# A change to a kernel

A Trainium2 kernel in Tile. Each change is traced through the code before it is run; then its result is given, and at the end why.

## The inputs

From the reference program:

~~~python
kernel_name = 'mk_xattn_seq_d4_seqx_r4_6c2546'
~~~

The reference program's inputs, by name, type and shape:

~~~text
x: float32 [16, 128, 256]
ctx_1024: float32 [16, 128, 256]
mask_BxS2_ik1: int32 [16, 128]
mask_1x1xSxS2_fk1: float32 [1, 1, 128, 128]
mask_Bx1x1xS2_fk0: float32 [16, 1, 1, 128]
mask_SxS_bk1: bool [128, 128]
L0_xattn_Wq: float32 [256, 256]
L0_xattn_Wk: float32 [256, 256]
L0_xattn_Wv: float32 [256, 256]
L0_xattn_Wo: float32 [256, 256]
L0_xattn_W1: float32 [256, 1024]
L0_xattn_b1: float32 [1024]
L0_xattn_W2: float32 [1024, 256]
L0_xattn_b2: float32 [256]
L0_xattn_ln1_g: float32 [256]
L0_xattn_ln1_b: float32 [256]
L0_xattn_ln2_g: float32 [256]
L0_xattn_ln2_b: float32 [256]
L1_xattn_ln1_g: float32 [256]
L1_xattn_ln1_b: float32 [256]
L1_xattn_ln2_g: float32 [256]
L1_xattn_ln2_b: float32 [256]
L1_xattn_ln3_g: float32 [256]
L1_xattn_ln3_b: float32 [256]
L1_xattn_a1_wq: float32 [256, 256]
L1_xattn_a1_wk: float32 [256, 256]
L1_xattn_a1_wv: float32 [256, 256]
L1_xattn_a1_wo: float32 [256, 256]
L1_xattn_a1_bo: float32 [256]
L1_xattn_a2_wq: float32 [256, 256]
L1_xattn_a2_wk: float32 [256, 256]
L1_xattn_a2_wv: float32 [256, 256]
L1_xattn_a2_wo: float32 [256, 256]
L1_xattn_a2_bo: float32 [256]
L1_xattn_ff_w1: float32 [256, 2048]
L1_xattn_ff_b1: float32 [2048]
L1_xattn_ff_w2: float32 [1024, 256]
L1_xattn_ff_b2: float32 [256]
L1_xattn_d_q1: float32 [1]
L1_xattn_d_k1: float32 [1]
L1_xattn_d_v1: float32 [1]
L1_xattn_d_w1: float32 [1]
L1_xattn_d_q2: float32 [1]
L1_xattn_d_k2: float32 [1]
L1_xattn_d_v2: float32 [1]
L1_xattn_d_w2: float32 [1]
L2_xattn_mha1_wq: float32 [256, 256]
L2_xattn_mha1_bq: float32 [256]
L2_xattn_mha1_wk: float32 [256, 256]
L2_xattn_mha1_bk: float32 [256]
L2_xattn_mha1_wv: float32 [256, 256]
L2_xattn_mha1_bv: float32 [256]
L2_xattn_mha1_wo: float32 [256, 256]
L2_xattn_mha1_bo: float32 [256]
L2_xattn_mha2_wq: float32 [256, 256]
L2_xattn_mha2_bq: float32 [256]
L2_xattn_mha2_wk: float32 [256, 256]
L2_xattn_mha2_bk: float32 [256]
L2_xattn_mha2_wv: float32 [256, 256]
L2_xattn_mha2_bv: float32 [256]
L2_xattn_mha2_wo: float32 [256, 256]
L2_xattn_mha2_bo: float32 [256]
L2_xattn_ffn_w1: float32 [256, 1024]
L2_xattn_ffn_b1: float32 [1024]
L2_xattn_ffn_w2: float32 [1024, 256]
L2_xattn_ffn_b2: float32 [256]
L2_xattn_ln1_g: float32 [256]
L2_xattn_ln1_b: float32 [256]
L2_xattn_ln2_g: float32 [256]
L2_xattn_ln2_b: float32 [256]
L2_xattn_ln3_g: float32 [256]
L2_xattn_ln3_b: float32 [256]
L3_xattn_ca_qw: float32 [256, 256]
L3_xattn_ca_qb: float32 [256]
L3_xattn_ca_kw: float32 [256, 256]
L3_xattn_ca_kb: float32 [256]
L3_xattn_ca_vw: float32 [256, 256]
L3_xattn_ca_vb: float32 [256]
L3_xattn_ca_ow: float32 [256, 256]
L3_xattn_ca_ob: float32 [256]
L3_xattn_sa_qw: float32 [256, 256]
L3_xattn_sa_qb: float32 [256]
L3_xattn_sa_kw: float32 [256, 256]
L3_xattn_sa_kb: float32 [256]
L3_xattn_sa_vw: float32 [256, 256]
L3_xattn_sa_vb: float32 [256]
L3_xattn_sa_ow: float32 [256, 256]
L3_xattn_sa_ob: float32 [256]
L3_xattn_w1: float32 [256, 1024]
L3_xattn_b1: float32 [1024]
L3_xattn_w2: float32 [1024, 256]
L3_xattn_b2: float32 [256]
L3_xattn_ln1_g: float32 [256]
L3_xattn_ln1_b: float32 [256]
L3_xattn_ln2_g: float32 [256]
L3_xattn_ln2_b: float32 [256]
L3_xattn_ln3_g: float32 [256]
L3_xattn_ln3_b: float32 [256]
~~~

## The kernel

This version passes the check below.

~~~python
from contextlib import ExitStack
import concourse.bass as bass
import concourse.tile as tile
from concourse import mybir
from concourse.masks import make_identity
from concourse._compat import with_exitstack
F32 = mybir.dt.float32
BF16 = mybir.dt.bfloat16
I32 = mybir.dt.int32
U8 = mybir.dt.uint8
AF = mybir.ActivationFunctionType
ALU = mybir.AluOpType
AX = mybir.AxisListType
P = 128
B, S, D, H, DH, FF = 16, 128, 256, 16, 16, 1024
GB = 4
NG = B // GB
NT = GB * S
MAGIC = 12582912.0
OFFSET = 13
NEG = -3.0e38
COLS = [
    ("L0_xattn_b1", 8),
    ("L1_xattn_ln1_g", 2), ("L1_xattn_ln1_b", 2), ("L1_xattn_ln2_g", 2), ("L1_xattn_ln2_b", 2),
    ("L1_xattn_ln3_g", 2), ("L1_xattn_ln3_b", 2), ("L1_xattn_ff_b1", 16),
    ("L2_xattn_mha1_bq", 2), ("L2_xattn_mha1_bk", 2), ("L2_xattn_mha2_bq", 2), ("L2_xattn_mha2_bk", 2),
    ("L2_xattn_ffn_b1", 8),
    ("L3_xattn_ca_qb", 2), ("L3_xattn_ca_kb", 2), ("L3_xattn_sa_qb", 2), ("L3_xattn_sa_kb", 2),
    ("L3_xattn_b1", 8),
    ("L3_xattn_ln1_g", 2), ("L3_xattn_ln1_b", 2), ("L3_xattn_ln2_g", 2), ("L3_xattn_ln2_b", 2),
    ("L3_xattn_ln3_g", 2), ("L3_xattn_ln3_b", 2),
]
ROWS = [
    "L0_xattn_ln1_g", "L0_xattn_ln1_b", "L0_xattn_b2", "L0_xattn_ln2_g", "L0_xattn_ln2_b",
    "L1_xattn_a1_bo", "L1_xattn_a2_bo", "L1_xattn_ff_b2",
    "L2_xattn_mha1_bv", "L2_xattn_mha1_bo", "L2_xattn_ln1_g", "L2_xattn_ln1_b",
    "L2_xattn_mha2_bv", "L2_xattn_mha2_bo", "L2_xattn_ln2_g", "L2_xattn_ln2_b",
    "L2_xattn_ffn_b2", "L2_xattn_ln3_g", "L2_xattn_ln3_b",
    "L3_xattn_ca_vb", "L3_xattn_ca_ob", "L3_xattn_sa_vb", "L3_xattn_sa_ob", "L3_xattn_b2",
]
DELTAS = ["L1_xattn_d_q1", "L1_xattn_d_k1", "L1_xattn_d_v1", "L1_xattn_d_w1",
          "L1_xattn_d_q2", "L1_xattn_d_k2", "L1_xattn_d_v2", "L1_xattn_d_w2"]
SQUARE = [
    ["L0_xattn_Wq", "L0_xattn_Wk", "L0_xattn_Wv", "L0_xattn_Wo"],
    [f"L1_xattn_a{i}_w{c}" for i in (1, 2) for c in "qkvo"],
    [f"L2_xattn_mha{i}_w{c}" for i in (1, 2) for c in "qkvo"],
    [f"L3_xattn_{a}_{c}w" for a in ("ca", "sa") for c in "qkvo"],
]
WIDE = [["L0_xattn_W1", "L0_xattn_W2"], ["L1_xattn_ff_w1", "L1_xattn_ff_w2"],
        ["L2_xattn_ffn_w1", "L2_xattn_ffn_w2"], ["L3_xattn_w1", "L3_xattn_w2"]]
WEIGHTS = [n for layer in range(4) for n in SQUARE[layer] + WIDE[layer]]
@with_exitstack
def decoder_stack_kernel(ctx: ExitStack, tc: tile.TileContext, a: dict, out: bass.AP):
    nc = tc.nc
    const = ctx.enter_context(tc.tile_pool(name="const", bufs=1))
    keep = ctx.enter_context(tc.tile_pool(name="keep", bufs=1))
    wpool = ctx.enter_context(tc.tile_pool(name="wpool", bufs=1))
    rowp = ctx.enter_context(tc.tile_pool(name="rowp", bufs=12))
    work = ctx.enter_context(tc.tile_pool(name="work", bufs=2))
    small = ctx.enter_context(tc.tile_pool(name="small", bufs=4))
    ps_s = ctx.enter_context(tc.tile_pool(name="ps_s", bufs=2, space=bass.MemoryType.PSUM))
    ps_w = ctx.enter_context(tc.tile_pool(name="ps_w", bufs=4, space=bass.MemoryType.PSUM))
    def psum(shape, dtype=F32):
        return ps_w.tile(shape, dtype, tag="w", name="psw")
    xs, ctxs = [], []
    for g in range(NG):
        x_g = keep.tile([P, GB, D], F32, tag=f"x{g}", name=f"x{g}")
        nc.sync.dma_start(out=x_g, in_=a["x"][g * GB : (g + 1) * GB].rearrange("b p d -> p b d"))
        xs.append(x_g)
    ident = const.tile([P, P], F32, tag="ident", name="ident")
    make_identity(nc, ident)
    ident_b = const.tile([P, P], BF16, tag="identb", name="ident_b")
    nc.vector.tensor_copy(ident_b, ident)
    eps = {}
    for v in (1e-5, 1e-6):
        eps[v] = const.tile([P, 1], F32, tag=f"eps{v}", name="eps")
        nc.gpsimd.memset(eps[v], v)
    parity = const.tile([P, 2], F32, tag="parity", name="parity")
    nc.sync.dma_start(out=parity, in_=a["parity"])
    n_cols = sum(n for _, n in COLS)
    cols_sb = const.tile([P, n_cols], F32, tag="cols", name="cols_sb")
    nc.sync.dma_start(out=cols_sb, in_=a["cols"])
    col, at = {}, 0
    for name, n in COLS:
        col[name] = cols_sb[:, at : at + n]
        at += n
    tokmask = const.tile([P, B], I32, tag="tokmask", name="tokmask")
    nc.sync.dma_start(out=tokmask, in_=a["tokmask"])
    keep8 = const.tile([P, B], F32, tag="keep8", name="keep8")
    nc.vector.tensor_scalar(keep8, tokmask, 0.0, 0.125, ALU.not_equal, ALU.mult)
    squares, wides = {}, {}
    def load_weights(layer):
        for n in SQUARE[layer]:
            squares[n] = wpool.tile([P, 2, D], F32, tag="sq", name=n, bufs=10)
            nc.sync.dma_start(out=squares[n], in_=a[n].rearrange("(k p) m -> p k m", p=P))
        w1, w2 = WIDE[layer]
        parts = []
        for i in range(a[w1].shape[1] // FF):
            t = wpool.tile([P, 2, FF], F32, tag="w1", name=f"{w1}_{i}", bufs=3)
            nc.sync.dma_start(out=t, in_=a[w1][:, i * FF : (i + 1) * FF].rearrange("(k p) m -> p k m", p=P))
            parts.append(t)
        wides[w1] = parts
        wides[w2] = wpool.tile([P, FF // P, D], F32, tag="w2", name=w2, bufs=2)
        nc.sync.dma_start(out=wides[w2], in_=a[w2].rearrange("(k p) m -> p k m", p=P))
    rows = {}
    def load_rows(layer):
        for i, n in enumerate(ROWS):
            if n.startswith(f"L{layer}_"):
                rows[n] = rowp.tile([P, D], F32, tag="row", name=n)
                nc.sync.dma_start(out=rows[n], in_=a["rows"][i : i + 1].partition_broadcast(P))
    def transposed(src, evacuate=None, pool=work, tag="g4", name="tT"):
        t = pool.tile([P, 2, NT], F32, tag=tag, name=name, **({"bufs": 10} if tag == "g4" else {}))
        for c in range(2):
            ps = psum([P, NT])
            for j in range(GB):
                nc.tensor.transpose(ps[:, j * S : (j + 1) * S], src[:, j, c * P : (c + 1) * P], ident)
            if evacuate is None:
                nc.scalar.copy(t[:, c, :], ps)
            else:
                evacuate(t[:, c, :], ps, c)
        return t
    def features_first(w, t, m):
        ps = psum([P, NT])
        for k in range(2):
            nc.tensor.matmul(ps, lhsT=w[:, k, m * P : (m + 1) * P], rhs=t[:, k, :], start=(k == 0), stop=(k == 1))
        return ps
    def tokens_first(w, t, j0, nk=2, lhs=None):
        ps = psum([P, 2, D])
        for jj in range(2):
            j = j0 + jj
            for k in range(nk):
                lhsT = t[:, k, j * S : (j + 1) * S] if lhs is None else lhs(k, j)
                nc.tensor.matmul(ps[:, jj, :], lhsT=lhsT, rhs=w[:, k, :], start=(k == 0), stop=(k == nk - 1))
        return ps
    def normalized(x_g, e):
        st = small.tile([P, GB, 6], F32, tag="st", name="st")
        mv = small.tile([P, GB, 2], F32, tag="mv", name="mv")
        for j in range(GB):
            nc.vector.bn_stats(st[:, j, :], x_g[:, j, :])
            nc.vector.bn_aggr(mv[:, j, :], st[:, j, :])
        std = small.tile([P, GB], F32, tag="std", name="std")
        nc.scalar.activation(std, mv[:, :, 1], AF.Sqrt, bias=eps[e])
        rstd = small.tile([P, GB], F32, tag="rstd", name="rstd")
        nc.vector.reciprocal(rstd, std)
        xh = work.tile([P, GB, D], F32, tag="g4", name="xh", bufs=10)
        for j in range(GB):
            nc.vector.tensor_scalar(
                xh[:, j, :], x_g[:, j, :], mv[:, j, 0:1], rstd[:, j : j + 1], ALU.subtract, ALU.mult
            )
        return xh
    def add_row(x_g, name):
        nc.gpsimd.tensor_tensor(x_g, x_g, rows[name].unsqueeze(1).to_broadcast([P, GB, D]), ALU.add)
    def post_norm(x_g, e, gain, bias):
        xh = normalized(x_g, e)
        nc.gpsimd.tensor_tensor(xh, xh, rows[gain].unsqueeze(1).to_broadcast([P, GB, D]), ALU.mult)
        nc.gpsimd.tensor_tensor(x_g, xh, rows[bias].unsqueeze(1).to_broadcast([P, GB, D]), ALU.add)
    def pre_norm_T(x_g, e, gain, bias):
        xh = normalized(x_g, e)
        def evacuate(dst, ps, c):
            nc.scalar.activation(
                dst, ps, AF.Identity, bias=col[bias][:, c : c + 1], scale=col[gain][:, c : c + 1]
            )
        return transposed(xh, evacuate)
    def add_to(x_g, ps, j0):
        nc.vector.tensor_tensor(x_g[:, j0 : j0 + 2, :], ps, x_g[:, j0 : j0 + 2, :], ALU.add)
    def ffn(x_g, t, layer, b1, func):
        w1, w2 = WIDE[layer]
        hs = []
        for f in range(FF // P):
            if f % 2 == 0:
                hs.append(work.tile([P, 2, NT], F32, tag="g4", name="ffh", bufs=10))
            dst = hs[-1][:, f % 2, :]
            if layer == 1:
                gate = work.tile([P, NT], F32, tag="y", name="gate", bufs=4)
                pg = features_first(wides[w1][1], t, f)
                nc.scalar.activation(gate, pg, AF.Gelu, bias=col[b1][:, 8 + f : 9 + f])
                pa = features_first(wides[w1][0], t, f)
                nc.vector.scalar_tensor_tensor(dst, pa, col[b1][:, f : f + 1], gate, ALU.add, ALU.mult)
            else:
                ps = features_first(wides[w1][0], t, f)
                nc.scalar.activation(dst, ps, func, bias=col[b1][:, f : f + 1])
            yield
        for j0 in (0, 2):
            ps = tokens_first(
                wides[w2], None, j0, nk=FF // P,
                lhs=lambda k, j: hs[k // 2][:, k % 2, j * S : (j + 1) * S],
            )
            add_to(x_g, ps, j0)
            yield
    def heads_of(half):
        return [8 * c + 2 * (2 * half + sl) + i for sl in range(2) for c in range(2) for i in range(2)]
    def scores(qT, kz, j, half):
        ps = ps_s.tile([P, 2, 512], F32, tag="s", name="pss")
        for c in range(2):
            for sl in range(2):
                r = slice(32 * (2 * half + sl), 32 * (2 * half + sl) + 32)
                nc.tensor.matmul(
                    ps[:, sl, c * 256 : (c + 1) * 256].rearrange("p (i k) -> p i k", i=2),
                    lhsT=qT[r, c, j * S : (j + 1) * S],
                    rhs=kz[r, c, :, j * S : (j + 1) * S],
                    start=True,
                    stop=True,
                )
        return ps.rearrange("p s (n k) -> p (s n) k", k=S)
    def wide(v):
        return v.unsqueeze(2).to_broadcast([P, 8, S])
    def attention(x_g, soft, out_of, wo, qT, kz, dtype, v_of, dv):
        steps = [(j, half) for j in range(GB) for half in range(2)]
        probs, o_ps = {}, {}
        oT = work.tile([P, 2, NT], F32, tag="g4", name="oT", bufs=10)
        for n in range(len(steps) + 1):
            if n < len(steps):
                j, half = steps[n]
                probs[n] = soft(scores(qT, kz, j, half), j, half)
            yield
            if n == 0:
                continue
            j, half = steps[n - 1]
            e = probs.pop(n - 1)
            eT = work.tile([P, 8, S], dtype, tag="L", name="eT", bufs=5)
            per = 4 if dtype == F32 else 8
            for q0 in range(0, 8, per):
                pt = psum([P, per, S], dtype)
                for q in range(per):
                    nc.tensor.transpose(pt[:, q, :], e[:, q0 + q, :], ident if dtype == F32 else ident_b)
                nc.scalar.copy(eT[:, q0 : q0 + per, :], pt)
            if half == 0:
                o_ps[j] = psum([P, H, dv])
            for q, h in enumerate(heads_of(half)):
                nc.tensor.matmul(o_ps[j][:, h, :], lhsT=eT[:, q, :], rhs=v_of(j, h), start=True, stop=True)
            if half == 1:
                o = work.tile([P, D], F32, tag="o", name="o")
                out_of(o, o_ps.pop(j), j)
                pt = psum([P, 2, S])
                for c in range(2):
                    nc.tensor.transpose(pt[:, c, :], o[:, c * P : (c + 1) * P], ident)
                nc.scalar.copy(oT[:, :, j * S : (j + 1) * S], pt)
                if j % 2 == 1:
                    add_to(x_g, tokens_first(wo, oT, j - 1), j - 1)
    def feature_attention(g):
        x_g, cT = xs[g], ctxs[g]
        wq, wk, wv, wo = (squares[n] for n in SQUARE[0])
        xT = transposed(x_g)
        q = work.tile([P, GB, DH, H], F32, tag="g4", name="q0", bufs=10)
        k = work.tile([P, GB, DH, H], F32, tag="g4", name="k0", bufs=10)
        v = work.tile([P, GB, H, DH], F32, tag="g4", name="v0", bufs=10)
        for j0 in (0, 2):
            pq = tokens_first(wq, xT, j0)
            for jj in range(2):
                b = g * GB + j0 + jj
                nc.scalar.activation(
                    q[:, j0 + jj], pq[:, jj, :].rearrange("p (h d) -> p d h", d=DH), AF.Copy,
                    scale=keep8[:, b : b + 1],
                )
            pk = tokens_first(wk, cT, j0)
            for jj in range(2):
                nc.scalar.copy(k[:, j0 + jj], pk[:, jj, :].rearrange("p (h d) -> p d h", d=DH))
            pv = tokens_first(wv, cT, j0)
            nc.scalar.copy(v[:, j0 : j0 + 2].rearrange("p j h d -> p (j h d)"), pv.rearrange("p j f -> p (j f)"))
        def contracted(dst, left, right):
            for j in range(GB):
                for d0 in range(0, DH, 4):
                    prod = work.tile([P, 4, 16, 16], F32, tag="L", name="prod", bufs=5)
                    eng = nc.gpsimd if (d0 // 4) % 2 else nc.vector
                    eng.tensor_tensor(
                        prod,
                        left[:, j, d0 : d0 + 4, :].unsqueeze(2).to_broadcast([P, 4, 16, 16]),
                        right[:, j].unsqueeze(1).to_broadcast([P, 4, 16, 16]),
                        ALU.mult,
                    )
                    nc.vector.tensor_reduce(
                        dst[:, j, d0 : d0 + 4, :].rearrange("p d m -> p (d m)"),
                        prod.rearrange("p d m n -> p (d m) n"), AX.X, ALU.add,
                    )
                yield
        e = work.tile([P, GB, DH, DH], F32, tag="g4", name="e0", bufs=10)
        yield from contracted(e, q, k)
        rows_of_e = e.rearrange("p j d m -> p (j d) m")
        m = small.tile([P, GB * DH], F32, tag="m0", name="m0", bufs=2)
        nc.vector.tensor_reduce(m, rows_of_e, AX.X, ALU.max)
        spread = lambda t: t.unsqueeze(2).to_broadcast([P, GB * DH, DH])
        nc.vector.tensor_tensor(rows_of_e, rows_of_e, spread(m), ALU.subtract)
        nc.scalar.activation(rows_of_e, rows_of_e, AF.Exp)
        s = small.tile([P, GB * DH], F32, tag="s0", name="s0", bufs=2)
        nc.vector.tensor_reduce(s, rows_of_e, AX.X, ALU.add)
        nc.vector.reciprocal(s, s)
        o = work.tile([P, GB, DH, H], F32, tag="g4", name="o0", bufs=10)
        yield from contracted(o, e, v)
        rows_of_o = o.rearrange("p j d h -> p (j d) h")
        nc.vector.tensor_tensor(rows_of_o, rows_of_o, spread(s), ALU.mult)
        oT = transposed(o.rearrange("p j d h -> p j (d h)"))
        for j0 in (0, 2):
            add_to(x_g, tokens_first(wo, oT, j0), j0)
    dl = const.tile([P, 8], F32, tag="dl", name="dl")
    rdl = const.tile([P, 8], F32, tag="rdl", name="rdl")
    sgn = const.tile([P, 2], F32, tag="sgn", name="sgn")
    sc = const.tile([P, 2], F32, tag="sc", name="sc")
    dwv = const.tile([P, 2], F32, tag="dwv", name="dwv")
    def prepare_deltas():
        nc.sync.dma_start(out=dl, in_=a["deltas"].partition_broadcast(P))
        nc.vector.reciprocal(rdl, dl)
        d = dl.rearrange("p (i n) -> p i n", n=4)
        nc.vector.tensor_tensor(sc, d[:, :, 0], d[:, :, 1], ALU.mult)
        nc.vector.tensor_scalar(sgn, sc, 0.0, 2.0, ALU.is_ge, ALU.mult)
        nc.vector.tensor_scalar(sgn, sgn, -1.0, None, ALU.add)
        nc.vector.tensor_tensor(sc, sc, sgn, ALU.mult)
        nc.vector.tensor_scalar(sc, sc, 0.25, None, ALU.mult)
        nc.vector.tensor_tensor(dwv, d[:, :, 2], d[:, :, 3], ALU.mult)
    def quantized_attention(g, i, hT, kvT, ws):
        wq, wk, wv, wo = ws
        delta = lambda n: rdl[:, 4 * i + n : 4 * i + n + 1]
        one = lambda t: t[:, i : i + 1]
        def rounded(ps, n):
            y = work.tile([P, NT], F32, tag="y", name="y", bufs=4)
            nc.vector.tensor_scalar(y, ps, delta(n), MAGIC, ALU.mult, ALU.add)
            nc.vector.tensor_scalar(y, y, MAGIC - 128.0, MAGIC + 127.0, ALU.max, ALU.min)
            return y
        qkv = work.tile([P, 8 * NT], BF16, tag="kz", name="qkv")
        qT = qkv[:, 0 : 2 * NT].rearrange("p (c t) -> p c t", c=2)
        kz = qkv[:, 2 * NT : 6 * NT].rearrange("p (c i t) -> p c i t", c=2, i=2)
        v = qkv[:, 6 * NT : 8 * NT].rearrange("p (j f) -> p j f", j=GB)
        for c in range(2):
            y = rounded(features_first(wq, hT, c), 0)
            nc.gpsimd.tensor_scalar(qT[:, c, :], y, -MAGIC, one(sgn), ALU.add, ALU.mult)
            y = rounded(features_first(wk, kvT, c), 1)
            for par in range(2):
                nc.gpsimd.tensor_scalar(kz[:, c, par, :], y, -MAGIC, parity[:, par : par + 1], ALU.add, ALU.mult)
        for j0 in (0, 2):
            y = rounded(tokens_first(wv, kvT, j0).rearrange("p j f -> p (j f)"), 2)
            nc.gpsimd.tensor_scalar(
                v[:, j0 : j0 + 2, :].rearrange("p j f -> p (j f)"), y, -MAGIC, 1.0, ALU.add, ALU.mult
            )
        def soft(ps, j, half):
            m = small.tile([P, 8], F32, tag="m", name="m")
            nc.vector.tensor_reduce(m, ps, AX.X, ALU.max)
            e = work.tile([P, 8, S], F32, tag="L", name="e", bufs=5)
            nc.vector.tensor_tensor(e, ps, wide(m), ALU.subtract)
            nc.scalar.activation(e, e, AF.Exp, scale=one(sc))
            r = small.tile([P, 8], F32, tag="r", name="r")
            nc.vector.tensor_reduce(r, e, AX.X, ALU.add)
            nc.vector.reciprocal(r, r)
            nc.vector.tensor_scalar(r, r, delta(3), 0.0, ALU.mult, ALU.max)
            nc.gpsimd.tensor_tensor(e, e, wide(r), ALU.mult)
            nc.vector.tensor_scalar(e, e, MAGIC, MAGIC + 255.0, ALU.add, ALU.min)
            eb = work.tile([P, 8, S], BF16, tag="y", name="eb", bufs=4)
            nc.vector.tensor_scalar(eb, e, -MAGIC, None, ALU.add)
            return eb
        def out_of(o, ps, j):
            nc.scalar.activation(o, ps.rearrange("p h d -> p (h d)"), AF.Copy, scale=one(dwv))
        yield from attention(xs[g], soft, out_of, wo, qT, kz, BF16, lambda j, h: v[:, j, h * DH : (h + 1) * DH], DH)
    def bias_columns(bq, bk):
        t = const.tile([P, 6], F32, tag=f"bias_{bq}", name="bias_qk")
        nc.vector.tensor_scalar(t[:, 0:2], col[bq], 0.25, None, ALU.mult)
        for par in range(2):
            nc.vector.tensor_scalar(
                t[:, 2 + 2 * par : 4 + 2 * par], col[bk], parity[:, par : par + 1], None, ALU.mult
            )
        return t
    def plain_attention(g, qxT, kvT, ws, biases, bv, mask=None, may_be_empty=False):
        wq, wk, wv, wo = ws
        qT = work.tile([P, 2, NT], F32, tag="g4", name="qT", bufs=10)
        kz = work.tile([P, 2, 2, NT], F32, tag="kz", name="kz")
        for c in range(2):
            ps = features_first(wq, qxT, c)
            nc.scalar.activation(qT[:, c, :], ps, AF.Identity, bias=biases[:, c : c + 1], scale=0.25)
            ps = features_first(wk, kvT, c)
            for par in range(2):
                nc.scalar.activation(
                    kz[:, c, par, :], ps, AF.Identity,
                    bias=biases[:, 2 + 2 * par + c : 3 + 2 * par + c], scale=parity[:, par : par + 1],
                )
        v = work.tile([P, GB, H, DH + 1], F32, tag="va", name="va")
        nc.gpsimd.memset(v[:, :, :, DH : DH + 1], 1.0)
        for j0 in (0, 2):
            ps = tokens_first(wv, kvT, j0)
            for jj in range(2):
                nc.vector.tensor_tensor(
                    v[:, j0 + jj, :, 0:DH], ps[:, jj, :].rearrange("p (h d) -> p h d", d=DH),
                    rows[bv].rearrange("p (h d) -> p h d", d=DH), ALU.add,
                )
        alive = {}
        def soft(ps, j, half):
            e = work.tile([P, 8, S], F32, tag="L", name="e", bufs=5)
            src = ps
            if mask is not None:
                nc.vector.tensor_tensor(e, ps, mask(j).unsqueeze(1).to_broadcast([P, 8, S]), ALU.add)
                src = e
            m = small.tile([P, 8], F32, tag="m", name="m")
            nc.vector.tensor_reduce(m, src, AX.X, ALU.max)
            if may_be_empty:
                if half == 0:
                    alive[j] = small.tile([P, H], F32, tag="alive", name="alive")
                nc.vector.tensor_scalar(
                    alive[j].rearrange("p (c s i) -> p s c i", c=2, i=2)[:, 2 * half : 2 * half + 2],
                    m.rearrange("p (s c i) -> p s c i", c=2, i=2), NEG / 2, None, ALU.is_gt,
                )
            nc.vector.tensor_tensor(e, src, wide(m), ALU.subtract)
            nc.scalar.activation(e, e, AF.Exp)
            return e
        def out_of(o, ps, j):
            r = small.tile([P, H], F32, tag="rs", name="rs")
            if may_be_empty:
                ok = alive.pop(j)
                nc.vector.tensor_tensor(r, ps[:, :, DH], ok, ALU.mult)
                nc.vector.reciprocal(r, r)
                nc.vector.tensor_tensor(r, r, ok, ALU.mult)
            else:
                nc.vector.reciprocal(r, ps[:, :, DH])
            nc.vector.tensor_tensor(
                o.rearrange("p (h d) -> p h d", d=DH), ps[:, :, 0:DH],
                r.unsqueeze(2).to_broadcast([P, H, DH]), ALU.mult,
            )
        yield from attention(xs[g], soft, out_of, wo, qT, kz, F32, lambda j, h: v[:, j, h, :], DH + 1)
    load_weights(0)
    load_rows(0)
    for g in range(NG):
        c_g = work.tile([P, GB, D], F32, tag="g4", name="c_g", bufs=10)
        nc.sync.dma_start(out=c_g, in_=a["ctx_1024"][g * GB : (g + 1) * GB].rearrange("b p d -> p b d"))
        ctxs.append(transposed(c_g, pool=keep, tag=f"cT{g}", name=f"cT{g}"))
    load_weights(1)
    load_rows(1)
    prepare_deltas()
    m1 = const.tile([P, S], F32, tag="m1", name="m1")
    nc.sync.dma_start(out=m1, in_=a["mask_1x1xSxS2_fk1"])
    nc.vector.tensor_scalar(m1, m1, -1.0e9, None, ALU.mult)
    m3u = const.tile([P, S // 4], I32, tag="m3u", name="m3u")
    nc.sync.dma_start(out=m3u, in_=a["mask_SxS_bk1"])
    m3 = const.tile([P, S], F32, tag="m3", name="m3")
    nc.vector.tensor_scalar(m3, m3u.bitcast(U8), NEG, None, ALU.mult)
    bias_qk = {
        n: bias_columns(*n)
        for n in [
            ("L2_xattn_mha1_bq", "L2_xattn_mha1_bk"), ("L2_xattn_mha2_bq", "L2_xattn_mha2_bk"),
            ("L3_xattn_ca_qb", "L3_xattn_ca_kb"), ("L3_xattn_sa_qb", "L3_xattn_sa_kb"),
        ]
    }
    def layer0(g):
        x_g = xs[g]
        yield from feature_attention(g)
        post_norm(x_g, 1e-5, "L0_xattn_ln1_g", "L0_xattn_ln1_b")
        t = transposed(x_g)
        add_row(x_g, "L0_xattn_b2")
        yield from ffn(x_g, t, 0, "L0_xattn_b1", AF.Relu)
        post_norm(x_g, 1e-5, "L0_xattn_ln2_g", "L0_xattn_ln2_b")
    def layer1(g):
        x_g, sq = xs[g], [squares[n] for n in SQUARE[1]]
        hT = pre_norm_T(x_g, 1e-5, "L1_xattn_ln1_g", "L1_xattn_ln1_b")
        add_row(x_g, "L1_xattn_a1_bo")
        yield from quantized_attention(g, 0, hT, hT, sq[:4])
        hT = pre_norm_T(x_g, 1e-5, "L1_xattn_ln2_g", "L1_xattn_ln2_b")
        add_row(x_g, "L1_xattn_a2_bo")
        yield from quantized_attention(g, 1, hT, ctxs[g], sq[4:])
        hT = pre_norm_T(x_g, 1e-5, "L1_xattn_ln3_g", "L1_xattn_ln3_b")
        add_row(x_g, "L1_xattn_ff_b2")
        yield from ffn(x_g, hT, 1, "L1_xattn_ff_b1", None)
    def layer2(g):
        x_g, sq = xs[g], [squares[n] for n in SQUARE[2]]
        m2 = work.tile([P, GB, S], F32, tag="m2", name="m2")
        nc.gpsimd.dma_start(
            out=m2.rearrange("p j k -> p (j k)"),
            in_=a["mask_Bx1x1xS2_fk0"][g : g + 1].partition_broadcast(P),
        )
        nc.gpsimd.tensor_scalar(m2, m2, -1.0e9, 1.0, ALU.mult, ALU.mult)
        t = transposed(x_g)
        add_row(x_g, "L2_xattn_mha1_bo")
        biases = bias_qk["L2_xattn_mha1_bq", "L2_xattn_mha1_bk"]
        yield from plain_attention(g, t, t, sq[:4], biases, "L2_xattn_mha1_bv", mask=lambda j: m1)
        post_norm(x_g, 1e-6, "L2_xattn_ln1_g", "L2_xattn_ln1_b")
        t = transposed(x_g)
        add_row(x_g, "L2_xattn_mha2_bo")
        biases = bias_qk["L2_xattn_mha2_bq", "L2_xattn_mha2_bk"]
        yield from plain_attention(
            g, t, ctxs[g], sq[4:], biases, "L2_xattn_mha2_bv", mask=lambda j: m2[:, j, :]
        )
        post_norm(x_g, 1e-6, "L2_xattn_ln2_g", "L2_xattn_ln2_b")
        t = transposed(x_g)
        add_row(x_g, "L2_xattn_ffn_b2")
        yield from ffn(x_g, t, 2, "L2_xattn_ffn_b1", AF.Relu)
        post_norm(x_g, 1e-6, "L2_xattn_ln3_g", "L2_xattn_ln3_b")
    def layer3(g):
        x_g, sq = xs[g], [squares[n] for n in SQUARE[3]]
        hT = pre_norm_T(x_g, 1e-5, "L3_xattn_ln1_g", "L3_xattn_ln1_b")
        add_row(x_g, "L3_xattn_ca_ob")
        biases = bias_qk["L3_xattn_ca_qb", "L3_xattn_ca_kb"]
        yield from plain_attention(g, hT, ctxs[g], sq[:4], biases, "L3_xattn_ca_vb")
        hT = pre_norm_T(x_g, 1e-5, "L3_xattn_ln2_g", "L3_xattn_ln2_b")
        add_row(x_g, "L3_xattn_sa_ob")
        biases = bias_qk["L3_xattn_sa_qb", "L3_xattn_sa_kb"]
        yield from plain_attention(
            g, hT, hT, sq[4:], biases, "L3_xattn_sa_vb", mask=lambda j: m3, may_be_empty=True
        )
        hT = pre_norm_T(x_g, 1e-5, "L3_xattn_ln3_g", "L3_xattn_ln3_b")
        add_row(x_g, "L3_xattn_b2")
        yield from ffn(x_g, hT, 3, "L3_xattn_b1", AF.Gelu)
        nc.sync.dma_start(out=out[g * GB : (g + 1) * GB].rearrange("b p d -> p b d"), in_=x_g)
    entered = [0] * 4
    def stream(first):
        for n, layer in enumerate((layer0, layer1, layer2, layer3)):
            entered[n] += 1
            if entered[n] == 2 and n in (1, 2):
                load_weights(n + 1)
                load_rows(n + 1)
            for g in range(first, NG, 2):
                yield from layer(g)
    early, late = stream(0), stream(1)
    for _ in range(OFFSET):
        next(early)
    streams = [early, late]
    while streams:
        for st in list(streams):
            if next(st, streams) is streams:
                streams.remove(st)
def kernel(**inputs):
    import numpy as _np
    import concourse.bacc as _bacc
    import concourse.tile as _tile
    from concourse import mybir as _mybir
    from concourse.bass_utils import run_bass_kernel_spmd as _run
    given = {n: _np.asarray(v) for n, v in inputs.items()}
    laid = {n: given[n] for n in ["x", "ctx_1024"] + WEIGHTS}
    laid["cols"] = _np.concatenate([given[n].reshape(k, P).T for n, k in COLS], axis=1)
    laid["rows"] = _np.stack([given[n] for n in ROWS])
    laid["deltas"] = _np.concatenate([given[n] for n in DELTAS]).reshape(1, 8)
    laid["tokmask"] = given["mask_BxS2_ik1"].T
    laid["mask_1x1xSxS2_fk1"] = given["mask_1x1xSxS2_fk1"].reshape(S, S)
    laid["mask_Bx1x1xS2_fk0"] = given["mask_Bx1x1xS2_fk0"].reshape(NG, GB * S)
    laid["mask_SxS_bk1"] = _np.ascontiguousarray(given["mask_SxS_bk1"]).view(_np.int32)
    half = (_np.arange(P) // DH) % 2
    laid["parity"] = _np.stack([half == 0, half == 1], axis=1).astype(_np.float32)
    nc = _bacc.Bacc("TRN2", target_bir_lowering=False, num_devices=1)
    arrays, args = {}, {}
    for name, v in laid.items():
        v = _np.ascontiguousarray(v)
        arrays[f"in_{name}_dram"] = v
        args[name] = nc.dram_tensor(f"in_{name}_dram", v.shape, _mybir.dt.from_np(v.dtype), kind="ExternalInput").ap()
    out = nc.dram_tensor("out_0_dram", (B, S, D), F32, kind="ExternalOutput").ap()
    with _tile.TileContext(nc) as tc:
        decoder_stack_kernel(tc, args, out)
    r = _run(nc, [arrays], core_ids=[0])
    return r.results[0]["out_0_dram"]
~~~

## The check

Each version is built for the chip and then run in the instruction-level simulator with its race detector on. The run must end, and the outputs must be finite and agree with the reference within bounds. A version can fail by a data race, a semaphore race, a deadlock, NaN or inf, wrong values, a read of memory that it has not written, or a refusal by the build. The simulator fills memory that was never written with NaN and refuses most reads of bytes that still belong to an earlier tile. Tile gives a tile its slot at its first write; tiles of one tag take their slots in the order in which the code first writes them, while other ready work may be reordered; a deadlock over slots is found when the kernel is built. The race detector takes semaphore waits and drains, with what follows from them, as order. Queue order serves between TensorE's matmuls and transposes, except in the row-tile case below; on another engine it does not order a compute instruction's write after an earlier compute instruction's read, whatever the distance. It also counts as data races, when nothing orders them, two engines on one PSUM bank and 32-partition quadrant, reads included; two matmuls from different row tiles of one tiling mode into one bank and quadrant; and two Pool instructions in which different Q7 cores both read or both write the same 16 partitions, the cores being counted from each operand's start partition. A wait on an engine's compute instruction covers its earlier compute instructions. Most reads of SBUF or PSUM bytes last written under another tensor's name are refused, padding included.

## Change 1, to the kernel above

~~~diff
--- before.py
+++ after.py
@@ -75,6 +75,10 @@
     for v in (1e-5, 1e-6):
         eps[v] = const.tile([P, 1], F32, tag=f"eps{v}", name="eps")
         nc.gpsimd.memset(eps[v], v)
+    ones2 = const.tile([P, 2, 32], F32, tag="ones2", name="ones2")
+    nc.gpsimd.memset(ones2, 0.0)
+    for i in range(2):
+        nc.gpsimd.memset(ones2[:, i, DH * i : DH * i + DH], 1.0)
     parity = const.tile([P, 2], F32, tag="parity", name="parity")
     nc.sync.dma_start(out=parity, in_=a["parity"])
     n_cols = sum(n for _, n in COLS)
@@ -93,10 +97,11 @@
         for n in SQUARE[layer]:
             squares[n] = wpool.tile([P, 2, D], F32, tag="sq", name=n, bufs=10)
             nc.sync.dma_start(out=squares[n], in_=a[n].rearrange("(k p) m -> p k m", p=P))
+    def load_wide(layer):
         w1, w2 = WIDE[layer]
         parts = []
         for i in range(a[w1].shape[1] // FF):
-            t = wpool.tile([P, 2, FF], F32, tag="w1", name=f"{w1}_{i}", bufs=3)
+            t = wpool.tile([P, 2, FF], F32, tag="w1", name=f"{w1}_{i}", bufs=2)
             nc.sync.dma_start(out=t, in_=a[w1][:, i * FF : (i + 1) * FF].rearrange("(k p) m -> p k m", p=P))
             parts.append(t)
         wides[w1] = parts
@@ -204,9 +209,13 @@
         return ps.rearrange("p s (n k) -> p (s n) k", k=S)
     def wide(v):
         return v.unsqueeze(2).to_broadcast([P, 8, S])
-    def attention(x_g, soft, out_of, wo, qT, kz, dtype, v_of, dv):
+    def value_tile(dtype):
+        vz = work.tile([P, GB, 8, 4, DH], dtype, tag="va", name="vz")
+        nc.gpsimd.memset(vz[:, :, :, 1:3, :], 0.0)
+        return vz
+    def attention(x_g, soft, out_of, wo, qT, kz, dtype, vz, sums):
         steps = [(j, half) for j in range(GB) for half in range(2)]
-        probs, o_ps = {}, {}
+        probs, eTs = {}, []
         oT = work.tile([P, 2, NT], F32, tag="g4", name="oT", bufs=10)
         for n in range(len(steps) + 1):
             if n < len(steps):
@@ -218,23 +227,28 @@
             j, half = steps[n - 1]
             e = probs.pop(n - 1)
             eT = work.tile([P, 8, S], dtype, tag="L", name="eT", bufs=5)
+            eTs.append(eT)
             per = 4 if dtype == F32 else 8
             for q0 in range(0, 8, per):
                 pt = psum([P, per, S], dtype)
                 for q in range(per):
                     nc.tensor.transpose(pt[:, q, :], e[:, q0 + q, :], ident if dtype == F32 else ident_b)
                 nc.scalar.copy(eT[:, q0 : q0 + per, :], pt)
-            if half == 0:
-                o_ps[j] = psum([P, H, dv])
-            for q, h in enumerate(heads_of(half)):
-                nc.tensor.matmul(o_ps[j][:, h, :], lhsT=eT[:, q, :], rhs=v_of(j, h), start=True, stop=True)
             if half == 1:
-                o = work.tile([P, D], F32, tag="o", name="o")
-                out_of(o, o_ps.pop(j), j)
-                pt = psum([P, 2, S])
-                for c in range(2):
-                    nc.tensor.transpose(pt[:, c, :], o[:, c * P : (c + 1) * P], ident)
-                nc.scalar.copy(oT[:, :, j * S : (j + 1) * S], pt)
+                po = psum([P, 4, S])
+                for first in range(0, 4 if sums else 2, 2):
+                    for c in range(2):
+                        for i in range(2):
+                            for s in range(4):
+                                lhsT = ones2[:, i, :] if first else vz[:, j, 4 * c + s, 2 * i : 2 * i + 2, :].rearrange("p a d -> p (a d)")
+                                nc.tensor.matmul(
+                                    po[32 * s : 32 * s + 32, first + c, :],
+                                    lhsT=lhsT,
+                                    rhs=eTs[s // 2][:, 4 * (s % 2) + 2 * c + i, :],
+                                    start=(i == 0), stop=(i == 1),
+                                )
+                eTs = []
+                out_of(oT[:, :, j * S : (j + 1) * S], po)
                 if j % 2 == 1:
                     add_to(x_g, tokens_first(wo, oT, j - 1), j - 1)
     def feature_attention(g):
@@ -315,10 +329,10 @@
             nc.vector.tensor_scalar(y, ps, delta(n), MAGIC, ALU.mult, ALU.add)
             nc.vector.tensor_scalar(y, y, MAGIC - 128.0, MAGIC + 127.0, ALU.max, ALU.min)
             return y
-        qkv = work.tile([P, 8 * NT], BF16, tag="kz", name="qkv")
-        qT = qkv[:, 0 : 2 * NT].rearrange("p (c t) -> p c t", c=2)
-        kz = qkv[:, 2 * NT : 6 * NT].rearrange("p (c i t) -> p c i t", c=2, i=2)
-        v = qkv[:, 6 * NT : 8 * NT].rearrange("p (j f) -> p j f", j=GB)
+        qk = work.tile([P, 6 * NT], BF16, tag="kz", name="qk")
+        qT = qk[:, 0 : 2 * NT].rearrange("p (c t) -> p c t", c=2)
+        kz = qk[:, 2 * NT : 6 * NT].rearrange("p (c i t) -> p c i t", c=2, i=2)
+        vz = value_tile(BF16)
         for c in range(2):
             y = rounded(features_first(wq, hT, c), 0)
             nc.gpsimd.tensor_scalar(qT[:, c, :], y, -MAGIC, one(sgn), ALU.add, ALU.mult)
@@ -327,9 +341,12 @@
                 nc.gpsimd.tensor_scalar(kz[:, c, par, :], y, -MAGIC, parity[:, par : par + 1], ALU.add, ALU.mult)
         for j0 in (0, 2):
             y = rounded(tokens_first(wv, kvT, j0).rearrange("p j f -> p (j f)"), 2)
-            nc.gpsimd.tensor_scalar(
-                v[:, j0 : j0 + 2, :].rearrange("p j f -> p (j f)"), y, -MAGIC, 1.0, ALU.add, ALU.mult
-            )
+            for jj in range(2):
+                nc.gpsimd.tensor_scalar(
+                    vz[:, j0 + jj, :, 0:4:3, :],
+                    y[:, jj * D : (jj + 1) * D].rearrange("p (n i d) -> p n i d", i=2, d=DH),
+                    -MAGIC, 1.0, ALU.add, ALU.mult,
+                )
         def soft(ps, j, half):
             m = small.tile([P, 8], F32, tag="m", name="m")
             nc.vector.tensor_reduce(m, ps, AX.X, ALU.max)
@@ -345,9 +362,9 @@
             eb = work.tile([P, 8, S], BF16, tag="y", name="eb", bufs=4)
             nc.vector.tensor_scalar(eb, e, -MAGIC, None, ALU.add)
             return eb
-        def out_of(o, ps, j):
-            nc.scalar.activation(o, ps.rearrange("p h d -> p (h d)"), AF.Copy, scale=one(dwv))
-        yield from attention(xs[g], soft, out_of, wo, qT, kz, BF16, lambda j, h: v[:, j, h * DH : (h + 1) * DH], DH)
+        def out_of(dst, po):
+            nc.scalar.activation(dst, po[:, 0:2, :], AF.Copy, scale=one(dwv))
+        yield from attention(xs[g], soft, out_of, wo, qT, kz, BF16, vz, False)
     def bias_columns(bq, bk):
         t = const.tile([P, 6], F32, tag=f"bias_{bq}", name="bias_qk")
         nc.vector.tensor_scalar(t[:, 0:2], col[bq], 0.25, None, ALU.mult)
@@ -369,16 +386,14 @@
                     kz[:, c, par, :], ps, AF.Identity,
                     bias=biases[:, 2 + 2 * par + c : 3 + 2 * par + c], scale=parity[:, par : par + 1],
                 )
-        v = work.tile([P, GB, H, DH + 1], F32, tag="va", name="va")
-        nc.gpsimd.memset(v[:, :, :, DH : DH + 1], 1.0)
+        vz = value_tile(F32)
         for j0 in (0, 2):
             ps = tokens_first(wv, kvT, j0)
             for jj in range(2):
                 nc.vector.tensor_tensor(
-                    v[:, j0 + jj, :, 0:DH], ps[:, jj, :].rearrange("p (h d) -> p h d", d=DH),
-                    rows[bv].rearrange("p (h d) -> p h d", d=DH), ALU.add,
+                    vz[:, j0 + jj, :, 0:4:3, :], ps[:, jj, :].rearrange("p (n i d) -> p n i d", i=2, d=DH),
+                    rows[bv].rearrange("p (n i d) -> p n i d", i=2, d=DH), ALU.add,
                 )
-        alive = {}
         def soft(ps, j, half):
             e = work.tile([P, 8, S], F32, tag="L", name="e", bufs=5)
             src = ps
@@ -388,30 +403,17 @@
             m = small.tile([P, 8], F32, tag="m", name="m")
             nc.vector.tensor_reduce(m, src, AX.X, ALU.max)
             if may_be_empty:
-                if half == 0:
-                    alive[j] = small.tile([P, H], F32, tag="alive", name="alive")
-                nc.vector.tensor_scalar(
-                    alive[j].rearrange("p (c s i) -> p s c i", c=2, i=2)[:, 2 * half : 2 * half + 2],
-                    m.rearrange("p (s c i) -> p s c i", c=2, i=2), NEG / 2, None, ALU.is_gt,
-                )
+                nc.vector.scalar_tensor_tensor(m, m, NEG / 2, m, ALU.is_gt, ALU.mult)
             nc.vector.tensor_tensor(e, src, wide(m), ALU.subtract)
             nc.scalar.activation(e, e, AF.Exp)
             return e
-        def out_of(o, ps, j):
-            r = small.tile([P, H], F32, tag="rs", name="rs")
-            if may_be_empty:
-                ok = alive.pop(j)
-                nc.vector.tensor_tensor(r, ps[:, :, DH], ok, ALU.mult)
-                nc.vector.reciprocal(r, r)
-                nc.vector.tensor_tensor(r, r, ok, ALU.mult)
-            else:
-                nc.vector.reciprocal(r, ps[:, :, DH])
-            nc.vector.tensor_tensor(
-                o.rearrange("p (h d) -> p h d", d=DH), ps[:, :, 0:DH],
-                r.unsqueeze(2).to_broadcast([P, H, DH]), ALU.mult,
-            )
-        yield from attention(xs[g], soft, out_of, wo, qT, kz, F32, lambda j, h: v[:, j, h, :], DH + 1)
+        def out_of(dst, po):
+            r = work.tile([P, 2, S], F32, tag="o", name="r")
+            nc.vector.reciprocal(r, po[:, 2:4, :])
+            nc.vector.tensor_tensor(dst, po[:, 0:2, :], r, ALU.mult)
+        yield from attention(xs[g], soft, out_of, wo, qT, kz, F32, vz, True)
     load_weights(0)
+    load_wide(0)
     load_rows(0)
     for g in range(NG):
         c_g = work.tile([P, GB, D], F32, tag="g4", name="c_g", bufs=10)
@@ -493,7 +495,7 @@
         add_row(x_g, "L3_xattn_b2")
         yield from ffn(x_g, hT, 3, "L3_xattn_b1", AF.Gelu)
         nc.sync.dma_start(out=out[g * GB : (g + 1) * GB].rearrange("b p d -> p b d"), in_=x_g)
-    entered = [0] * 4
+    entered, left = [0] * 4, [0] * 4
     def stream(first):
         for n, layer in enumerate((layer0, layer1, layer2, layer3)):
             entered[n] += 1
@@ -502,6 +504,9 @@
                 load_rows(n + 1)
             for g in range(first, NG, 2):
                 yield from layer(g)
+            left[n] += 1
+            if left[n] == 2 and n < 3:
+                load_wide(n + 1)
     early, late = stream(0), stream(1)
     for _ in range(OFFSET):
         next(early)
~~~

### Trace

1. Diff, in order.
 - `ones2`: const tile [P,2,32] F32, 256 bytes, three Pool memsets.
 - `load_wide` split out of `load_weights`; tag `w1` goes from 3 to 2 bufs.
 - `value_tile`: tag `va`, [P,4,8,4,16], 2 bufs, with a memset of groups 1:3.
 - `attention`: `o_ps` is gone. `eTs` keeps the tag `L` tiles of both halves, and `po` (one `w` bank) is filled by column-tiled matmuls.
 - `quantized_attention`: `qk` shrinks to 6*NT BF16, and V goes to `vz`.
 - `plain_attention`: `vz`; `alive` is replaced by a masked `m`; `r` takes tag `o`.
 - `stream`: `left[n] == 2` calls `load_wide(n + 1)`.

2. Is space enough? `va` was 4*16*17*4 = 4352 bytes and is now 8192, times 2 bufs: +7680. `w1` drops one slot of 2*1024*4 = 8192. `ones2` adds 256. Tags `alive` and `rs` go, 4*64 bytes each: -512. The net is -768. `kz` keeps its size from the F32 tile, 8192 bytes. `po` is 4*128*4 = 2048 bytes, one bank. The space closes.

3. Is `wides` for a layer filled before `ffn` reads it? Yields per group: layer 0 has 4+4+10 = 18, the other layers 9+9+10 = 28. A stream takes two groups, so 36, 56, 56, 56. The late stream leaves layer 0 in its call 37, when early has made call 50. Early's first layer 1 `ffn` runs in call 36+19 = 55. For layer 2 the numbers are 106 against 111, for layer 3 162 against 167. Each load is traced first. With two `w1` slots, `L1_xattn_ff_w1_1` waits for the layer 0 tile, whose readers are all traced by then. This closes.

4. Are the matmuls legal? `lhsT` is [128,32] and the output is `po[32 * s : 32 * s + 32, ...]`, starting at 0/32/64/96. All use K=128, so they are column tiles and not different row tiles. Group (c,s) opens with i=0 and closes with i=1 before the next c touches the same quadrant. A later start clears bits of finished groups only, and the Trainium skill's PSUM page says that bits are cleared, not data. No sum is lost.

5. Are the indices right? `heads_of` puts q = 4*sl + 2*c + i for head 8c + 2(2*half+sl) + i. The new rhs is `eTs[s // 2][:, 4 * (s % 2) + 2 * c + i, :]`, the same head with s = 2*half+sl. `vz[:, j, 4 * c + s, 2 * i : 2 * i + 2, :]` gives [v0,0] for i=0 and [0,v1] for i=1. `0:4:3` writes groups 0 and 3 and the memset writes 1 and 2, so all bytes are written. `ones2[:, i, :]` has ones in the matching 16 columns. Values agree.

6. Do the lifetimes on tag `L` (bufs=5) still fit? In plain attention both `e` and `eT` are tag `L` F32 tiles. Resume k of an attention first handles step k-3 (allocates eT_{k-3}), then allocates e_{k-1} and yields. Formerly eT was consumed by the matmuls of its own step, so a stream yielded with e_{k-1}, e_{k-2}: 2 tiles, 3 at peak. Two streams needed 2+3 = 5.

7. Now the matmuls run only under `if half == 1`, reading `eTs[0]` and `eTs[1]`. For odd k the step k-3 is half 0, so eT_{k-3} stays live across the yield. The stream then holds e_{k-1}, e_{k-2}, eT_{k-3}: 3 tiles. For even k the peak is 4. One stream alone fits in 5.

8. Do two streams meet inside plain attention? Early leads by `OFFSET` = 13. Early starts layer 2 in its call 93. Its call m within the group is followed by late call m-13. At m = 14 early is in its second attention with k = 5, and late makes call 93, the first of its own layer 2. Both are F32 from here.

9. By hand, counting `L` tiles that nothing traced so far can release:
 - m=14: early k=5 holds e4, e3, eT2. Late k=1 takes e0. Total 4.
 - m=15: early k=6 takes eT3, total 5, which fits. Then eT2, eT3, e3 go, and e5 comes: early holds e5, e4. Late k=2 takes e1. Total 4.
 - m=16: early k=7 takes eT4 (5), releases e4, takes e6 (5). Early holds e6, e5, eT4. Late k=3 needs eT0: a sixth.

10. Can any of those five be released first? Late e0 is freed by the transposes of step 0, whose `nc.scalar.copy(eT[:, q0 : q0 + per, :], pt)` needs eT0. The second group of four transposes needs only another `w` bank, so could e0 be freed through PSUM alone? The two `psum` tiles take two of four banks, and the transposes of e0 read e0 without eT0 having a slot. This corrects the claim: e0 can go once both sets of transposes are done, if banks are free. The copies then wait for the slot.

11. Does that rescue the schedule? With e0 gone, eT0 takes its slot, late holds e1 and eT0, and then late k=3 allocates e2: early 3 + late 2 + 1 = 6. The candidates are e1 (its transposes are traced later, in late k=4, after e2 in tag order), eT0 (read by matmuls with `eTs[1]`, but only after eT1), and early's e6, e5, eT4. Early k=8 transposes e5 into `w` banks, but its eT5 is ordered after e2. Releases through PSUM from later code are conceivable for e5: its transposes need no `L` slot.

12. Suppose e5 goes that way and e2 takes its slot. Held: e6, eT4, e1, eT0, e2; early's pending pt tiles hold two `w` banks. Next in tag order is eT5. e1's transposes of late k=4 would need two more `w` banks, but early k=8 also has `po` and the `wo` projection (step 5 is half 1, j=2: only `po`) ahead of them in the `w` order. `po`'s matmuls read both `eTs`, so `po` is first written after eT5. Banks are given in code order, so late k=4 gets none before `po`. eT4 is freed only by the `po` matmuls. e6 is transposed in k=9, behind that. Nothing frees a slot for eT5: a cycle.

13. Other places. In layer 1 the probabilities `eb` use tag `y`, so a stream keeps at most one eT across a yield and fits. In the empty-row path, `m` becomes 0, the sum 0 and the reciprocal inf. The old form also gave inf*0 there, so such rows evidently do not occur in the drawn inputs; the mask itself is not printed.

14. Weighing. Addressing, flags, space and wide loads hold. The tag `L` demand of two overlapping F32 attentions rises from 5 to 6 and more with `bufs=5`, and the tag orders of `L` and `w` close a wait cycle. That is met when the kernel is built, before any value exists. The forecast is a deadlock over slots.

Verdict before the run: it deadlocks (chance of passing: 7 in 100).

### Result

The version deadlocked.

~~~text
DeadlockException: Deadlock detected!
Tile m2_7008 (needed by I-7009, InstDMACopy from kernel.py::461) is waiting for a slot of tag 'm2' (without tag= or offset=, a tile's tag is its name) of pool 'work' (bufs=2); all of that tag's slots are held by m2_5091, m2_5992.
Tile L3_xattn_ca_vw_5970 (needed by I-5971, InstDMACopy from kernel.py::99) is waiting for a slot of tag 'sq' of pool 'wpool' (bufs=10); all of that tag's slots are held by L2_xattn_mha1_wk_2149, L2_xattn_mha1_wo_2153, L2_xattn_mha1_wq_2147, L2_xattn_mha1_wv_2151, L2_xattn_mha2_wk_2157, L2_xattn_mha2_wo_2161, L2_xattn_mha2_wq_2155, L2_xattn_mha2_wv_2159, L3_xattn_ca_kw_5968, L3_xattn_ca_qw_5966.
Tile L3_xattn_ca_ob_5984 (needed by I-5985, InstDMACopy from kernel.py::115) is waiting for a slot of tag 'row' of pool 'rowp' (bufs=12); all of that tag's slots are held by L2_xattn_ffn_b2_2179, L2_xattn_ln1_b_2169, L2_xattn_ln1_g_2167, L2_xattn_ln2_b_2177, L2_xattn_ln2_g_2175, L2_xattn_ln3_b_2183, L2_xattn_ln3_g_2181, L2_xattn_mha1_bo_2165, L2_xattn_mha1_bv_2163, L2_xattn_mha2_bo_2173, L2_xattn_mha2_bv_2171, L3_xattn_ca_vb_5982.
Tile vz_6725 (needed by I-6726, InstMemset from kernel.py::214) is waiting for a slot of tag 'va' of pool 'work' (bufs=2); all of that tag's slots are held by vz_5760, vz_6029.
Tile eT_6182 (needed by I-6188, InstTensorCopy from kernel.py::236) is waiting for a slot of tag 'L' of pool 'work' (bufs=5); all of that tag's slots are held by eT_6134, eT_6158, e_6128, e_6152, e_6176.
Tile psw_6249 (needed by I-6250, InstMatmult from kernel.py::235) is waiting for a slot of tag 'w' of pool 'ps_w' (bufs=4); all of that tag's slots are held by psw_6183, psw_6189, psw_6195, psw_6243.
Tile pss_6328 (needed by I-6329, InstMatmult from kernel.py::202) is waiting for a slot of tag 's' of pool 'ps_s' (bufs=2); all of that tag's slots are held by pss_6231, pss_6291.
If the tiles on a line above must be live at the same time, raise bufs= for their tag or give some of them another tag.
[cut]
~~~

## Trying a fix

Steps 7 and 12 found it: the matmuls wait for `half == 1`, so the half-0 `eT` outlives a yield. The `L` line fits: all five slots are held by eT_6134, eT_6158, e_6128, e_6152 and e_6176, while eT_6182 waits. Each `eT` must be consumed in its own step.

~~~diff
--- before.py
+++ after.py
@@ -216,5 +216,5 @@
     def attention(x_g, soft, out_of, wo, qT, kz, dtype, vz, sums):
         steps = [(j, half) for j in range(GB) for half in range(2)]
-        probs, eTs = {}, []
+        probs = {}
         oT = work.tile([P, 2, NT], F32, tag="g4", name="oT", bufs=10)
         for n in range(len(steps) + 1):
@@ -228,5 +228,4 @@
             e = probs.pop(n - 1)
             eT = work.tile([P, 8, S], dtype, tag="L", name="eT", bufs=5)
-            eTs.append(eT)
             per = 4 if dtype == F32 else 8
             for q0 in range(0, 8, per):
@@ -235,18 +234,18 @@
                     nc.tensor.transpose(pt[:, q, :], e[:, q0 + q, :], ident if dtype == F32 else ident_b)
                 nc.scalar.copy(eT[:, q0 : q0 + per, :], pt)
+            if half == 0:
+                po = psum([P, 4, S])
+            for first in range(0, 4 if sums else 2, 2):
+                for c in range(2):
+                    for i in range(2):
+                        for s in (2 * half, 2 * half + 1):
+                            lhsT = ones2[:, i, :] if first else vz[:, j, 4 * c + s, 2 * i : 2 * i + 2, :].rearrange("p a d -> p (a d)")
+                            nc.tensor.matmul(
+                                po[32 * s : 32 * s + 32, first + c, :],
+                                lhsT=lhsT,
+                                rhs=eT[:, 4 * (s % 2) + 2 * c + i, :],
+                                start=(i == 0), stop=(i == 1),
+                            )
             if half == 1:
-                po = psum([P, 4, S])
-                for first in range(0, 4 if sums else 2, 2):
-                    for c in range(2):
-                        for i in range(2):
-                            for s in range(4):
-                                lhsT = ones2[:, i, :] if first else vz[:, j, 4 * c + s, 2 * i : 2 * i + 2, :].rearrange("p a d -> p (a d)")
-                                nc.tensor.matmul(
-                                    po[32 * s : 32 * s + 32, first + c, :],
-                                    lhsT=lhsT,
-                                    rhs=eTs[s // 2][:, 4 * (s % 2) + 2 * c + i, :],
-                                    start=(i == 0), stop=(i == 1),
-                                )
-                eTs = []
                 out_of(oT[:, :, j * S : (j + 1) * S], po)
                 if j % 2 == 1:
~~~

A stream again yields with two `e` tiles and peaks at three, so two need 2+3 = 5 `L` slots, and no SBUF is added. Each half fills its own two quadrants of `po`, so its starts clear no open sum. New risk: `po` holds a `w` bank across a yield, as `o_ps` did; two streams hold two banks and two remain for the transposes. Values and races in the column-tiled matmuls, not yet run, are the remaining risk. Chance of passing: 87 in 100.

The patched version passed the check.

The run confirms that consuming each `eT` in its own step removes the deadlock, and that the new matmuls pass the value and race checks; the patched version was not run on a chip. The patch cures the fault. It gives up `po` staying within one step: its bank is again held across a `yield`. "Each `eT` must be consumed in its own step" is too strong, since more `L` slots, with space freed elsewhere, are another place to mend.

## Why change 1 failed

Tile gives a slot at a tile's first write, and the tiles of one tag are first written in code order. A slot must therefore come free without work that itself has to wait for the waiting tile; later code that does not wait for it may still free the slot. That rule comes from the check's statement. Before the change `o_ps` took each half's products at once, so every `eT` was read in its own step and two F32 streams fitted in `bufs=5`.

On a chip. The build stops while the instructions are being ordered, so no program exists and nothing reaches a chip.

The trace in hindsight. Steps 7 to 12 decided it. The five tiles in step 12, "e6, eT4, e1, eT0, e2", are exactly the message's e_6152, eT_6134, e_6128, eT_6158 and e_6176, with eT5 as eT_6182.

Step 12 is false in "`po` is first written after eT5". The s = 0 and 1 matmuls read `eTs[0]`, which is eT4, so `po` already holds bank psw_6195. Late k=4 then got psw_6243 for its first four transposes of e1, and to free e1 it lacked only psw_6249. The cycle stands.

Step 13 guessed that empty rows "evidently do not occur", with the mask not printed. The patched version keeps that code and passes, so it does not fail this check. The run also supports the closings on space, wide loads, indices and column tiles.

To carry over. When a change lets a tile live across a `yield` of interleaved generators, recount the live tiles of its tag over all streams at each pair of steps that can meet, and follow whether PSUM banks let the blocking reads finish.
